# A change to a kernel

A Trainium2 kernel in raw Bass for eight cores. Each change is traced through the code before it is run; then its result is given, and at the end why.

## The inputs

From the reference program:

~~~python
kernel_name = 'mk_lm_tower_d2_tok_ids2048_r4_9e42ef'
~~~

The reference program's inputs, by name, type and shape, before any split over the cores:

~~~text
x: int32 [4, 512]
L0_tok_ts_w: float32 [129]
L0_tok_pos_w: float32 [1023]
L0_attn_wq_a: float32 [384, 512]
L0_attn_q_norm_w: float32 [384]
L0_attn_wq_b: float32 [3072, 384]
L0_attn_wkv_a: float32 [192, 512]
L0_attn_kv_norm_w: float32 [128]
L0_attn_wkv_b: float32 [4096, 128]
L0_attn_wo: float32 [512, 2048]
L0_ffn_w_gate_up: float32 [2816, 512]
L0_ffn_w_down: float32 [512, 1408]
L1_attn_wq: float32 [512, 512]
L1_attn_wk: float32 [512, 256]
L1_attn_wv: float32 [512, 256]
L1_attn_wo: float32 [512, 512]
L1_ffn_c_fc: float32 [512, 2048]
L1_ffn_c_proj: float32 [512, 2048]
~~~

## The kernel

This version passes the check below. Parts that the changes do not touch are left out, as marked.

~~~python
from contextlib import ExitStack
import numpy as np
import concourse.bass as bass
from concourse import mybir
F32 = mybir.dt.float32
F32R = mybir.dt.float32r
BF16 = mybir.dt.bfloat16
I32 = mybir.dt.int32
ALU = mybir.AluOpType
ACT = mybir.ActivationFunctionType
AX = mybir.AxisListType.X
P = 128
NCORES = 8
S = 512
# ... lines 15 to 19 left out
NH = 16
# ... lines 21 to 30 left out
PAIRS, HALVES, HALF = NH // 2, NH, S // 2
# ... lines 32 to 75 left out
def tower_kernel(nc, a, out):
    ctx = ExitStack()
    with ctx:
# ... lines 79 to 88 left out
        PS = ctx.enter_context(nc.psum_tensor("PS", [P, 8, 512], F32))
# ... lines 90 to 112 left out
        def barrier(eng, clears=False):
# ... lines 114 to 190 left out
        wh_ready = sem("wh_ready"); wl_ready = sem("wl_ready"); qp_ps = sem("qp_ps")
# ... lines 192 to 195 left out
        C_TURNED = PS[:, TURN_BANK0, QLORA:QLORA + LORA]
        def part(t, u, x):
            return t[:, u, x * SPAN:(x + 1) * SPAN]
        def w_load(eng, h):
            wq = a["wq_b"].rearrange("(h d) k -> h d k", h=NH)
            wkv = a["wkv_b"].rearrange("(h u d) k -> h d u k", h=NH, u=2)
            wot = a["woT"].rearrange("(h d) n -> h d n", h=NH)
            u = h % W0_AHEAD
            if h >= W0_AHEAD:
                eng.wait_ge(wvo_ps, h - W0_AHEAD + 1)
            eng.dma_start(WQN[:, u, :], wq[h, 0:P, :]).then_inc(w_loaded[u], 16)
            eng.dma_start(WKV[:, u, :, :], wkv[h]).then_inc(w_loaded[u], 16)
            eng.dma_start(WOT[:, u, :], wot[h]).then_inc(w_loaded[u], 16)
        def w_store(eng, h):
            eng.wait_ge(wqk_sb, h + 1)
            eng.dma_start(wqk_scr[h], WQKE[:, h % 2, :, :]).then_inc(wqk_out[h % 2], 16)
        def head_weights(eng, u, h):
            eng.dma_start(WQ[:, u, :, :], wqk_scr[h]).then_inc(wq_loaded[u], 16)
        def rope_weights(eng, p):
            eng.dma_start(WR[:, p % 2, :, :], a["wpe"][p].rearrange("(k p) c -> p k c", p=P)).then_inc(wr_loaded[p % 2], 16)
        def split_weights(eng, h):
            u = h % 2
            eng.wait_ge(wq_loaded[u], 16 * (h // 2 + 1))
            if h >= 2:
                eng.wait_ge(qn_ps, h - 1)
            eng.tensor_scalar(WH[:, u, :, :], WQ[:, u, :, :], 1.0, 1.0, ALU.mult, ALU.mult).then_inc(wh_ready, 1)
            eng.wait_ge(wh_ready, h + 1)
            eng.tensor_tensor(WL[:, u, :, :], WQ[:, u, :, :], WH[:, u, :, :].bitcast(F32), ALU.subtract)\
               .then_inc(wl_ready, 1)
        def split_rope_weights(eng, p):
            u = p % 2
            eng.wait_ge(wr_loaded[u], 16 * (p // 2 + 1))
            if p >= 2:
                eng.wait_ge(qp_ps, 2 * p - 2)
            eng.tensor_scalar(WRH[:, u, :, :], WR[:, u, :, :], 1.0, 1.0, ALU.mult, ALU.mult).then_inc(rh_ready, 1)
            eng.wait_ge(rh_ready, p + 1)
            eng.tensor_tensor(WRL[:, u, :, :], WR[:, u, :, :], WRH[:, u, :, :].bitcast(F32), ALU.subtract)\
               .then_inc(rl_ready, 1)
        def e_sync(eng):
            eng.dma_start(SML[:, :], a["small"]).then_inc(s_small, 16)
            for h in range(3):
                w_load(eng, h)
            eng.dma_start(POSW[:, :], bass.AP(a["pos_w"].tensor, 0, [[1, P], [1, S + D - P]])).then_inc(s_pos, 16)
            eng.dma_start(CST[:, :], a["consts"][:, 0:C_N]).then_inc(s_const, 16)
            w_load(eng, 3)
            eng.dma_start(WA[:, :, :], a["waT"].rearrange("(k p) n -> p k n", p=P)).then_inc(s_wa, 16)
            for h in range(NH):
                w_store(eng, h)
                if h + W0_AHEAD < NH:
                    w_load(eng, h + W0_AHEAD)
                if h == 6:
                    for p in range(2):
                        rope_weights(eng, p)
                    eng.dma_start(TRIG[:, :, :], a["consts"][:, C_ROPEQ:].rearrange("p (r n) -> p r n", r=2))\
                       .then_inc(trig_loaded, 16)
                if h == 8:
                    for u in range(2):
                        eng.wait_ge(wqk_out[u], 16)
                        head_weights(eng, u, u)
        def e_pool(eng):
            eng.memset(NHALF[:, :], -0.5).then_inc(s_pre, 1)
            eng.memset(ONES[:, :], 1.0).then_inc(s_pre, 1)
            def value_low(n):
                eng.wait_ge(hi_ready, HIS * (n + 1))
                f = OPS[:, :, n * P:(n + 1) * P]
                eng.tensor_tensor(f[:, VLO, :], CN[:, n % 2, :], f[:, VH, :].bitcast(F32), ALU.subtract).then_inc(vlo_ready, 1)
            def rstd(n):
                eng.wait_ge(ln_var_ready, n + 1)
                eng.tensor_tensor(LNS[:, LRSTD, n:n + 1], LNS[:, LSQ, n:n + 1], NHALF[:, 0:1], ALU.pow).then_inc(ln_ready, 1)
            def rms(n):
                eng.wait_ge(ssq_ready, 2 * n + 2)
                eng.tensor_scalar(MSQ[:, n, :], SSQ[:, n, :], 1e-6, 1.0, ALU.add, ALU.mult).then_inc(msq_ready, 1)
                eng.wait_ge(msq_ready, n + 1)
                eng.tensor_tensor(RMS[:, n, :], MSQ[:, n, :], NHALF[:, 0:2], ALU.pow).then_inc(rms_ready, 1)
            rstd(0)
            rstd(1)
            rms(0)
            value_low(0)
            rstd(2)
            rms(1)
# ... lines 276 to 284 stand in the diff
            value_low(3)
        def e_act(eng):
            def exponent(n):
                if n >= 2:
                    eng.wait_ge(mask_ready, (n - 1) * PASSES)
                for x in range(PARTS):
                    eng.wait_ge(expo_ready, PARTS * n + x + 1)
                    eng.activation(part(EXB, n % 2, x), part(BITS, n % 2, x), ACT.Relu, bias=-127.0).then_inc(exb_ready, 1)
            def weights(*heads):
                for h in heads:
                    u = h % 2
                    eng.wait_ge(wqk_ps, h + 1)
                    if h >= 2:
                        eng.wait_ge(wqk_out[u], 16 * (h // 2))
                    eng.activation(flat(WQKE[:, u, :, :]), PS[:, QK_BANK, 0:QLORA], ACT.Copy).then_inc(wqk_sb, 1)
                    eng.wait_ge(wvo_ps, h + 1)
                    eng.activation(head_out_weights(h), PS[:, VO_BANK, :], ACT.Copy, scale=KVW).then_inc(wvo_sb, 1)
            def xnt(n):
                eng.wait_ge(xt_ps, n + 1)
                if n >= 2:
                    eng.wait_ge(raw_ps, n - 1)
                eng.activation(flat(XNT[:, n % 2, :, :]), PS[:, XT_BANK0, :], ACT.Copy).then_inc(xt_ready, 1)
            def squares(n):
                eng.wait_ge(raw_ps, n + 1)
                eng.activation(SQ[:, n % 2, QLORA:], RAW_C, ACT.Square, scale=LORA ** -0.5,
                               accum_out=SSQ[:, n, 0:1]).then_inc(ssq_ready, 1)
                eng.activation(SQ[:, n % 2, 0:QLORA], RAW_Q, ACT.Square, scale=QLORA ** -0.5,
                               accum_out=SSQ[:, n, 1:2]).then_inc(ssq_ready, 1)
            def latents(n):
                eng.wait_ge(rms_ready, n + 1)
                if n >= 2:
                    eng.wait_ge(kt_ps, n - 1)
                    eng.wait_ge(vlo_ready, n - 1)
                eng.activation(CN[:, n % 2, :], RAW_C, ACT.Copy, scale=RMS[:, n, 0:1]).then_inc(latent_ready, 1)
                eng.activation(QL[:, n % 2, :], RAW_Q, ACT.Copy, scale=RMS[:, n, 1:2]).then_inc(latent_ready, 1)
# ... lines 320 to 322 left out
                eng.activation(f[:, KH, :], KP_TURNED, ACT.Copy).then_inc(hi_ready, 1)
                for k in range(QK):
                    eng.activation(f[:, QH + k, :], PS[:, TURN_BANK0, k * P:(k + 1) * P], ACT.Copy, scale=QNS[:, k:k + 1])\
                       .then_inc(hi_ready, 1)
                eng.activation(f[:, CH_, :], C_TURNED, ACT.Copy, scale=KVW).then_inc(hi_ready, 1)
                eng.activation(f[:, VH, :], CN[:, n % 2, :], ACT.Copy).then_inc(hi_ready, 1)
            eng.dma_start(XB[:, :], a["x"].to_broadcast([P, S])).then_inc(s_ids, 16)
            exponent(0)
            weights(0)
            exponent(1)
            weights(1)
            weights(2)
            exponent(2)
            weights(3)
            weights(4)
            xnt(0)
            exponent(3)
            squares(0)
            latents(0)
            weights(5)
            xnt(1)
            eng.wait_ge(qns_ready, 1)
            high(0)
            weights(6)
            squares(1)
            latents(1)
            weights(7)
            high(1)
            xnt(2)
            weights(8, 9)
# ... lines 353 to 368 stand in the diff
                for part in range(3):
                    src = TSC if part == 0 else TSR[:, part - 1, :]
                    eng.tensor_copy(TSH[:, part, :], src).then_inc(s_tab, 1)
                    eng.wait_ge(s_tab, k + 1)
                    eng.tensor_copy(TSF[:, part, :], TSH[:, part, :]).then_inc(s_tab, 1)
                    eng.wait_ge(s_tab, k + 2)
                    k += 2
                    if part < 2:
                        eng.tensor_tensor(TSR[:, part, :], src, TSF[:, part, :], ALU.subtract).then_inc(s_tab, 1)
                        k += 1
                        eng.wait_ge(s_tab, k)
                for part in range(3):
                    eng.tensor_tensor(TAB[:, part, :, :], ID32.unsqueeze(1).to_broadcast([P, PASSES, 32]),
                                      TSF[:, part, :].unsqueeze(2).to_broadcast([P, PASSES, 32]), ALU.mult).then_inc(s_tab, 1)
            def expo(n):
                if n >= 2:
                    eng.wait_ge(exb_ready, PARTS * (n - 1))
                for r in range(4):
                    eng.tensor_scalar(BITS[:, n % 2, r * S:(r + 1) * S].bitcast(F32), XB[:, :], EXTF[:, 4 * n + r:4 * n + r + 1],
                                      None, ALU.subtract).then_inc(diff_ready, 1)
                for x in range(PARTS):
                    eng.wait_ge(diff_ready, 4 * n + 4 // PARTS * (x + 1))
                    b = part(BITS, n % 2, x)
                    eng.tensor_scalar(b, b, 1, 24, ALU.logical_shift_left, ALU.logical_shift_right).then_inc(expo_ready, 1)
            def masks(n, q0, q1):
                for q in range(q0, q1):
                    if q == 0:
                        eng.wait_ge(exb_ready, PARTS * (n + 1))
                    if n:
                        eng.wait_ge(mask_used, (n - 1) * PASSES + q + 1)
# ... lines 399 to 433 left out
            def low(n):
                f = OPS[:, :, n * P:(n + 1) * P]
                eng.wait_ge(hi_ready, HIS * n + 1)
                eng.tensor_tensor(f[:, KLO, :], KP_TURNED, f[:, KH, :].bitcast(F32), ALU.subtract).then_inc(lo_ready, 1)
                eng.wait_ge(hi_ready, HIS * n + QK + 2)
                for k in range(QK):
                    eng.scalar_tensor_tensor(f[:, QLO + k, :], PS[:, TURN_BANK0, k * P:(k + 1) * P], QNS[:, k:k + 1],
                                             f[:, QH + k, :].bitcast(F32), ALU.mult, ALU.subtract).then_inc(lo_ready, 1)
                eng.scalar_tensor_tensor(f[:, CLO, :], C_TURNED, KVW, f[:, CH_, :].bitcast(F32),
                                         ALU.mult, ALU.subtract).then_inc(lo_ready, 1)
# ... lines 444 to 453 left out
            masks(0, 3, PASSES)
            masks(1, 0, 2)
            expo(2)
            add_pos(0)
            moments(0)
            masks(1, 2, 4)
            norm(0)
            masks(1, 4, PASSES)
            eng.wait_ge(s_const, 16)
            eng.tensor_copy(IDB[:, :], ident).then_inc(s_pre, 1)
            eng.tensor_copy(MASKB[:, :], CST[:, C_MASK:C_MASK + P]).then_inc(s_pre, 1)
            expo(3)
            masks(2, 0, 3)
            add_pos(1)
            moments(1)
            masks(2, 3, 5)
            norm(1)
            masks(2, 5, 7)
            rope_key(0)
            masks(2, 7, PASSES)
            masks(3, 0, 4)
            low(0)
            add_pos(2)
            moments(2)
            masks(3, 4, 6)
            norm(2)
            masks(3, 6, PASSES)
            rope_key(1)
            low(1)
            add_pos(3)
# ... lines 484 to 494 stand in the diff
                for h in heads:
                    u = h % W0_AHEAD
                    eng.wait_ge(w_loaded[u], 48 * (h // W0_AHEAD) + 48)
                    if h:
                        eng.wait_ge(wqk_sb, h)
                    for k in range(QK):
                        mm = eng.matmul(PS[:, QK_BANK, k * P:(k + 1) * P], WQN[:, u, k * P:(k + 1) * P], WKV[:, u, 0, :],
                                        start=True, stop=True)
                    mm.then_inc(wqk_ps, 1)
                    if h:
                        eng.wait_ge(wvo_sb, h)
                    eng.matmul(PS[:, VO_BANK, :], WKV[:, u, 1, :], WOT[:, u, :], start=True, stop=True).then_inc(wvo_ps, 1)
            def buckets(n, q0, q1):
                for q in range(q0, q1):
                    eng.wait_ge(mask_ready, n * PASSES + q + 1)
                    if q == 0 and n >= 2:
                        eng.wait_ge(h_ready, n - 1)
                    for part in range(3):
                        for r in range(4):
                            mm = eng.matmul(PS[32 * r:32 * r + 32, n % 2, :], TAB[:, part, q, :],
                                            MSK[:, q, r * S:(r + 1) * S],
                                            start=(q == 0 and part == 0), stop=(q == PASSES - 1 and part == 2))
                    mm.then_inc(mask_used, 1)
            def xt(n):
                eng.wait_ge(xn_ready, n + 1)
                if n:
                    eng.wait_ge(xt_ready, n)
                else:
                    eng.wait_ge(s_const, 16)
                for k in range(KT):
# ... lines 525 to 539 left out
            def turn(n):
                u = n % 2
                eng.wait_ge(kp_ready, 2 * n + 2)
                if n:
                    eng.wait_ge(lo_ready, n * LOS)
                eng.transpose(KP_TURNED, KP[:, u, :], ident)
                eng.wait_ge(latent_ready, 2 * n + 2)
                eng.transpose(C_TURNED, CN[:, u, :], ident)
                for k in range(QK):
                    mm = eng.transpose(PS[:, TURN_BANK0, k * P:(k + 1) * P], QL[:, u, k * P:(k + 1) * P], ident)
                mm.then_inc(kt_ps, 1)
            weights(0)
            eng.wait_ge(s_tab, 11)
            eng.wait_ge(s_pre, 2)
            buckets(0, 0, 3)
            weights(1)
            buckets(0, 3, PASSES)
            weights(2)
            buckets(1, 0, 2)
            weights(3)
            buckets(1, 2, PASSES)
            xt(0)
            weights(4)
            buckets(2, 0, 2)
            for k in range(KT - 1):
                raw(0, k)
                buckets(2, 2 + k, 3 + k)
            raw(0, KT - 1)
            weights(5)
            xt(1)
            buckets(2, KT + 1, PASSES)
            turn(0)
            weights(6)
            for k in range(KT):
                buckets(3, k, k + 1)
                raw(1, k)
            weights(7)
            buckets(3, KT, PASSES)
            turn(1)
            xt(2)
            weights(8, 9)
            raw(2, *range(KT))
            xt(3)
            weights(10)
# ... lines 584 to 596 stand in the diff
                step(n, n % 2, lambda d: 0 <= n + d < NT)
        CUT, RING = INTER // 2, 3
        arena_f = ExitStack()
        W1Q = sb("W1Q", [P, KT, ROWS1], BF16, arena_f, "right")
        W2Q = sb("W2Q", [P, IT, D], BF16, arena_f, "right")
        SW = sb("SW", [P, ROWS1 + ROWS2], F32, arena_f, "right")
        arena_q = ExitStack()
        FW = sb("FW", [P, RING, CUT], F32, arena_q, "right")
        FAM = sb("FAM", [P, T1 + 2 * T2], F32, arena_q, "right")
        FSC = sb("FSC", [P, 2, T1 + T2], F32, arena_q, "right")
        scale_scr = nc.dram_tensor("scale_scr", [2, ROWS1 + ROWS2], F32, kind="Internal").ap()
        fw_in = [sem("fw_in%d" % i) for i in range(RING)]
        fw_used = sem("fw_used"); fw_max = sem("fw_max"); fw_scale = sem("fw_scale"); fw_scr = sem("fw_scr")
        fw_rows = sem("fw_rows"); fw_mul = sem("fw_mul")
        NATURAL = T1 + 2 * T2
        TURNED = KT * 4 + IT
        PEAKS, SCALE_AT, MULS = 5, 6, 3
        MULS_AT = NH - TURNED // MULS
        def ring_cols(i):
            if i < NATURAL:
                return D if i < T1 else CUT
            return CUT if i - NATURAL < KT * 4 else D
        def ring_load(eng, i):
            if i >= RING:
                eng.wait_ge(fw_used, i - RING + 1)
            if i < T1:
                src = a["w_gate_up"].rearrange("(p t) k -> t p k", p=P)[i]
            elif i < NATURAL:
                t, c = divmod(i - T1, 2)
                src = a["w_down"].rearrange("(p t) k -> t p k", p=P)[t][:, c * CUT:(c + 1) * CUT]
# ... lines 627 to 718 left out
        with ExitStack() as ar:
            QPC = sb("QPC", [P, HALF], F32, ar)
            QPF = sb("QPF", [P, HALF], F32, ar)
# ... lines 722 to 763 left out
            eng.tensor_reduce(WSUM[:, :], sums, AX, ALU.add).then_inc(mean_ready, 1)
            eng.wait_ge(mean_ready, 1)
            eng.tensor_scalar(WSC[:, 0:2], WSUM[:, :], 1.0 / (D * FF), 1e-5, ALU.mult, ALU.max).then_inc(mean_ready, 1)
            eng.wait_ge(mean_ready, 2)
            eng.reciprocal(WSC[:, 2:4], WSC[:, 0:2]).then_inc(mean_ready, 1)
        def piece_round(eng, i):
            w, scale = GW[:, i % GRING, :], 2 + i // (PIECES // 2)
            eng.wait_ge(piece_in[i % GRING], 16 * (i // GRING + 1))
            if i == 0:
                eng.wait_ge(mean_ready, 3)
            eng.tensor_scalar(w, w, WSC[:, scale:scale + 1], MAGIC, ALU.mult, ALU.add).then_inc(piece_rounded, 1)
        def piece_cut(eng, i):
            w = GW[:, i % GRING, :]
            eng.wait_ge(piece_rounded, i + 1)
            eng.tensor_scalar(w, w, MAGIC - 1.0, MAGIC + 1.0, ALU.max, ALU.min).then_inc(piece_clipped, 1)
        def piece_out(eng, i):
            if i < PIECES // 2:
                q = CFQ[:, i // 2, (i % 2) * PIECE:(i % 2 + 1) * PIECE]
            else:
                k = 2 * (i - PIECES // 2)
                q = flat(CPQ[:, k:k + 2, :])
            eng.wait_ge(piece_clipped, i + 1)
            eng.activation(q, GW[:, i % GRING, :], ACT.Copy, bias=-MAGIC).then_inc(piece_used, 1)
        qn_hi = sem("qn_hi"); qp_prod = sem("qp_prod"); qp_sum = sem("qp_sum"); qp_hi = sem("qp_hi")
        qn_ready = sem("qn_ready"); qp_ready = sem("qp_ready")
        s_ps = sem("s_ps"); max_ready = sem("max_ready"); p_ready = sem("p_ready"); rs_ready = sem("rs_ready")
        pn_ready = sem("pn_ready"); pt_ps = sem("pt_ps"); pt_hi = sem("pt_hi"); pt_ready = sem("pt_ready")
        ot_ps = sem("ot_ps")
        ot_ready = sem("ot_ready"); ot_hi = sem("ot_hi"); vo_hi = sem("vo_hi")
        vo_ready = [sem("vo_ready_pool"), sem("vo_ready_vector")]; w_done = sem("w_done"); res_done = sem("res_done")
        SB, PTB, QB = 4, 6, 7
# ... lines 795 to 802 stand in the diff
            p, i = divmod(j, 2)
            return QPS[:, 2 * (p % 2) + e, i * HALF:(i + 1) * HALF]
        def rows_of(e):
            return slice(e * ROPE, (e + 1) * ROPE)
        def out_part(part):
            return slice(0, S) if part is None else slice(part * HALF, (part + 1) * HALF)
        def out_count(h, part):
            return h + 1 + (part or 0)
        def split_product(eng, out, lhs, rhs, start, stop, skip=False):
            eng.matmul(out, lhs[0], rhs[0], start=start, stop=False, skip_group_check=skip)
            eng.matmul(out, lhs[0], rhs[1], start=False, stop=False, skip_group_check=skip)
            return eng.matmul(out, lhs[1], rhs[0], start=False, stop=stop, skip_group_check=skip)
        def rope(eng, j):
            q = slice((j % 2) * HALF, (j % 2 + 1) * HALF)
            eng.wait_ge(qp_ps, j + 1)
            if j:
                eng.wait_ge(qp_ready, 2 * j)
            eng.tensor_tensor(QPC[:, :], rope_psum(j), TRIG[:, 0, q], ALU.mult).then_inc(qp_prod, 1)
            for r in range(0, P, ROPE // 2):
                other = r ^ (ROPE // 2)
                eng.tensor_tensor(QPF[other:other + ROPE // 2, :], rope_psum(j)[r:r + ROPE // 2, :],
                                  TRIG[r:r + ROPE // 2, 1, q], ALU.mult).then_inc(qp_prod, 1)
            eng.wait_ge(qp_prod, ROTATIONS * (j + 1))
            eng.tensor_tensor(QPF[:, :], QPF[:, :], QPC[:, :], ALU.add).then_inc(qp_sum, 1)
        def rope_low(eng, j):
            eng.wait_ge(qp_hi, 2 * j + 2)
            for e in range(2):
                eng.tensor_tensor(rope_stack(j, e)[rows_of(1 - e), :], QPF[rows_of(e), :],
                                  rope_stack(j, e)[rows_of(e), :].bitcast(F32), ALU.subtract).then_inc(qp_ready, 1)
        def rope_high(eng, j):
            eng.wait_ge(qp_sum, j + 1)
            for e in range(2):
                eng.activation(rope_stack(j, e)[rows_of(e), :], QPF[rows_of(e), :], ACT.Copy).then_inc(qp_hi, 1)
        def query_rope(eng, j):
            p, i = divmod(j, 2)
            q = slice(i * HALF, (i + 1) * HALF)
            eng.wait_ge(rl_ready, p + 1)
            for k in range(QK):
                mm = split_product(eng, rope_psum(j), (WRH[:, p % 2, k, :], WRL[:, p % 2, k, :]),
                                   (OPS[:, QH + k, q], OPS[:, QLO + k, q]), k == 0, k == QK - 1)
            mm.then_inc(qp_ps, 1)
        def weights_low(eng, h):
            u, (ready, count) = h % 2, vo_at(h)
            eng.wait_ge(vo_hi, h + 1)
            eng.tensor_tensor(VOL[:, u, :], head_out_weights(h), VOH[:, u, :].bitcast(F32), ALU.subtract).then_inc(ready, 1)
        def a_sync(eng):
            for h in range(NH):
                if h == 2:
                    for u in range(2):
                        eng.wait_ge(wqk_out[u], 16 * (NH // 2))
                if h >= 2:
                    eng.wait_ge(wl_ready, h - 1)
                    head_weights(eng, h % 2, h)
                if h % 2 == 0 and h // 2 + 2 < PAIRS:
                    eng.wait_ge(rl_ready, h // 2 + 1)
                    rope_weights(eng, h // 2 + 2)
                weight_sync(eng, h)
            weight_sync(eng, NH)
        def a_pool(eng):
            def normalise(h, u, i):
                eng.wait_ge(rs_ready, h * TT + i + 1)
                eng.tensor_scalar(PR[:, i, 0:(i + 1) * P], PR[:, i, 0:(i + 1) * P], RSUM[:, u, i:i + 1],
                                  1.0, ALU.mult, ALU.mult).then_inc(pn_ready, 1)
            for h in range(NH):
# ... lines 867 to 870 left out
                for i in head_muls(h):
                    weight_mul(eng, i)
                if h + 2 < NH:
                    split_weights(eng, h + 2)
                if h % 2 == 0 and h // 2 + 2 < PAIRS:
                    split_rope_weights(eng, h // 2 + 2)
            for n in range(2):
                rstd_pool(eng, n, MV, f_moments_ready, f_var_ready, f_rstd_ready)
                fx_norm_pool(eng, n)
        def a_dve(eng):
            def query_low(h, u):
                eng.wait_ge(qn_hi, h + 1)
                eng.tensor_tensor(QNL[:, u, :], PS[:, QB, :], QNH[:, u, :].bitcast(F32), ALU.subtract).then_inc(qn_ready, 1)
            def tile_max(h, u, i):
                bank, col = tile_at(u, i)
                eng.wait_ge(s_ps, h * 3 + max(i, 1))
                eng.tensor_reduce(NMX[:, u, i:i + 1], PS[:, bank, col:col + (i + 1) * P], AX, ALU.max, negate=True)\
                   .then_inc(max_ready, 1)
            def tile_recip(h, u, i):
                eng.wait_ge(p_ready, h * TT + i + 1)
                eng.reciprocal(RSUM[:, u, i:i + 1], SUM[:, u, i:i + 1]).then_inc(rs_ready, 1)
            def turned_low(h, u, i):
                eng.wait_ge(pt_hi, h * 3 + i)
                if i == 1:
                    eng.tensor_tensor(PTL[:, 0, 0:P], PS[:, PTB, 0:P], PTH[:, 0, 0:P].bitcast(F32), ALU.subtract)
                col = P if i == 1 else 0
                eng.tensor_tensor(PTL[:, 0:i + 1, i * P:(i + 1) * P],
                                  PS[:, PTB, col:col + (i + 1) * P].rearrange("p (k q) -> p k q", q=P),
                                  PTH[:, 0:i + 1, i * P:(i + 1) * P].bitcast(F32), ALU.subtract).then_inc(pt_ready, 1)
            def head_out(h, u, part=None):
# ... lines 901 to 908 stand in the diff
            for h in range(NH):
                u, more = h % 2, h + 1 < NH
                weight_dve(eng, h, 0)
                tile_max(h, u, 2)
                tile_recip(h, u, 0)
                tile_recip(h, u, 1)
                tile_recip(h, u, 2)
                if h:
                    head_out(h - 1, 1 - u)
                weight_dve(eng, h, 1)
                tile_max(h, u, 3)
                tile_recip(h, u, 3)
                weight_dve(eng, h, 2)
# ... lines 922 to 934 stand in the diff
                weight_dve(eng, h, 4)
                if not more:
                    head_out(h, u, 0)
                turned_low(h, u, 3)
                for j in range(halves_by(h), halves_by(h + 1)):
                    rope_low(eng, j)
                if more:
                    tile_max(h + 1, 1 - u, 0)
                    tile_max(h + 1, 1 - u, 1)
            for t in range(2):
                attention_residual(eng, t)
            head_out(NH - 1, 1, 1)
            for i in head_muls(NH - 1):
                weight_round(eng, i)
            fx_dve(eng, 0)
        def a_act(eng):
            def query_high(h, u):
                eng.wait_ge(qn_ps, h + 1)
                eng.activation(QNH[:, u, :], PS[:, QB, :], ACT.Copy).then_inc(qn_hi, 1)
            def turned_high(h, u, i):
                eng.wait_ge(pt_ps, h * 3 + i)
                if i == 1:
                    eng.activation(PTH[:, 0, 0:P], PS[:, PTB, 0:P], ACT.Copy)
                col = P if i == 1 else 0
                eng.activation(PTH[:, 0:i + 1, i * P:(i + 1) * P],
                               PS[:, PTB, col:col + (i + 1) * P].rearrange("p (k q) -> p k q", q=P), ACT.Copy).then_inc(pt_hi, 1)
            def tile_exp(h, u, i):
                bank, col = tile_at(u, i)
                if i == 0 and h:
                    eng.wait_ge(pt_ps, h * 3)
                eng.wait_ge(max_ready, h * TT + max(i, 1) + 1)
                eng.activation(PR[:, i, 0:(i + 1) * P], PS[:, bank, col:col + (i + 1) * P], ACT.Exp,
                               bias=NMX[:, u, i:i + 1], accum_out=SUM[:, u, i:i + 1]).then_inc(p_ready, 1)
            def weights_high(h, u):
                eng.activation(VOH[:, u, :], head_out_weights(h), ACT.Copy).then_inc(vo_hi, 1)
            def out_high(h, u, part=None):
                q = out_part(part)
                eng.wait_ge(ot_ps, out_count(h, part))
                eng.activation(OTH[:, u, q], PS[:, QB, q], ACT.Copy).then_inc(ot_hi, 1)
            query_high(0, 0)
            rope_high(eng, 1)
            for h in range(NH):
                u, more = h % 2, h + 1 < NH
                tile_exp(h, u, 0)
                tile_exp(h, u, 1)
                tile_exp(h, u, 2)
                if h:
                    out_high(h - 1, 1 - u)
                tile_exp(h, u, TT - 1)
                turned_high(h, u, 1)
# ... lines 985 to 992 stand in the diff
                    out_high(h, u, 0)
                for i in pieces[:1]:
                    sum_act(eng, i)
                turned_high(h, u, 3)
                for j in range(halves_by(h), halves_by(h + 1)):
                    rope_high(eng, j)
                for i in pieces[1:]:
                    sum_act(eng, i)
            out_high(NH - 1, 1, 1)
        def a_pe(eng):
            def query_latent(h, u):
                eng.wait_ge(wl_ready, h + 1)
                for k in range(QK):
                    mm = split_product(eng, PS[:, QB, :], (WH[:, u, k, :], WL[:, u, k, :]),
                                       (OPS[:, QH + k, :], OPS[:, QLO + k, :]), k == 0, k == QK - 1)
                mm.then_inc(qn_ps, 1)
            def scores(h, u, i):
                p, e = divmod(h, 2)
                eng.wait_ge(qp_ready, 2 * (2 * p + (1 if i == 1 else 2)))
                if i == 1:
                    eng.wait_ge(qn_ready, h + 1)
                    if h:
                        eng.wait_ge(p_ready, h * TT - 1)
                elif i == 2:
                    if h:
                        eng.wait_ge(p_ready, h * TT)
                else:
                    eng.wait_ge(p_ready, h * TT + 2)
                for r in ((0, 1) if i == 1 else (i,)):
                    w = (r + 1) * P
                    t = slice(r * P, w)
                    bank, col = tile_at(u, r)
                    o = PS[:, bank, col:col + w]
                    split_product(eng, o, (QNH[:, u, t], QNL[:, u, t]), (OPS[:, CH_, 0:w], OPS[:, CLO, 0:w]), True, False)
                    stack = QPS[:, 2 * (p % 2) + e, t]
                    eng.matmul(o, stack, OPS[:, KH, 0:w], start=False, stop=False)
                    eng.matmul(o, stack, OPS[:, KLO, 0:w], start=False, stop=False)
                    mm = eng.matmul(o[:, t], IDB[:, :], MASKB[:, :], start=False, stop=True)
                mm.then_inc(s_ps, 1)
            def turn(h, u, i):
                eng.wait_ge(pn_ready, h * TT + i + 1)
                if 3 * h + i > 1:
                    eng.wait_ge(pt_ready, h * 3 + i - 1)
                if i == 1:
                    eng.transpose(PS[:, PTB, 0:P], PR[:, 0, 0:P], ident)
                col = P if i == 1 else 0
                for k in range(i + 1):
                    mm = eng.transpose(PS[:, PTB, col + k * P:col + (k + 1) * P], PR[:, i, k * P:(k + 1) * P], ident)
                mm.then_inc(pt_ps, 1)
            def values(h, part=None):
                tokens = out_part(part)
                eng.wait_ge(pt_ready, h * 3 + (1 if part == 0 else 3))
                eng.wait_ge(qp_prod, ROTATIONS * halves_by(h + 1))
                tiles = range(tokens.stop // P)
                for k in tiles:
                    q = slice(max(tokens.start, k * P), tokens.stop)
                    mm = split_product(eng, PS[:, QB, q], (OPS[:, VH, k * P:(k + 1) * P], OPS[:, VLO, k * P:(k + 1) * P]),
                                       (PTH[:, k, q], PTL[:, k, q]), k == 0, k == tiles[-1])
                mm.then_inc(ot_ps, 1)
            def project(h, u, tiles, part=None):
                eng.wait_ge(ot_ready, out_count(h, part))
                eng.wait_ge(*vo_at(h))
                for t in tiles:
                    q = slice(t * P, (t + 1) * P)
                    mm = split_product(eng, PS[:, t, :], (OTH[:, u, q], OTL[:, u, q]), (VOH[:, u, :], VOL[:, u, :]),
# ... lines 1058 to 1067 stand in the diff
                if h:
                    values(h - 1)
                scores(h, u, 3)
                turn(h, u, 1)
                if more:
                    if h:
                        eng.wait_ge(ot_ready, h)
                    query_latent(h + 1, 1 - u)
                if h:
                    project(h - 1, 1 - u, (0, 1))
                turn(h, u, 2)
                for j in range(halves_by(h), halves_by(h + 1)):
                    eng.wait_ge(qn_ready, h + 2)
                    query_rope(eng, j)
                if h:
                    project(h - 1, 1 - u, (2, 3))
                if not more:
                    values(h, 0)
                turn(h, u, 3)
                if more:
                    scores(h + 1, 1 - u, 1)
            project(NH - 1, 1, (0, 1), 0)
            values(NH - 1, 1)
            project(NH - 1, 1, (2, 3), 1)
        CH = [(0, 512), (512, 512), (1024, 384)]
        KVH = NH // 2
        KC = KVH * HD
        KT1 = sb("KT1", [P, KVH, S], F32R)
        VB = sb("VB", [P, TT, KVH, HD + 1], F32)
        BXT = sb("BXT", [P, TT, KT, P], F32)
# ... lines 1098 to 1134 left out
        def rstd_pool(eng, n, moments, s_moments, s_v, s_rstd, rows=(LSQ, LRSTD, LNM)):
# ... lines 1136 to 1411 left out
        def f_pe(eng):
# ... lines 1413 to 1425 left out
            def turn(n, u, *pieces):
                eng.wait_ge(f_hidden_rounded, n + 1)
                if n >= 2:
                    eng.wait_ge(k_stacked, 2)
                for c in pieces:
                    if c == 2:
                        eng.wait_ge(f_hidden_turned, HTURNS * n + 1)
                    elif n:
                        eng.wait_ge(f_hidden_turned, HTURNS * n)
                    for k in range(4 * c, min(4 * c + 4, IT)):
                        mm = eng.transpose(PS[:, HT_BANK[c], k % 4 * P:(k % 4 + 1) * P], HR[:, u, k * P:(k + 1) * P], ident)
                    mm.then_inc(f_hidden_ps, 1)
# ... lines 1438 to 1446 left out
            def step(n, u, on):
# ... lines 1448 to 1455 left out
                if on(-2):
                    turn(n - 2, u, 2)
                    down(n - 2, u)
                if last:
                    turn(n - 1, 1 - u, 0, 1, 2)
# ... lines 1461 to 1472 left out
                if on(-1) and not last:
                    turn(n - 1, 1 - u, 0, 1)
# ... lines 1475 to 1512 left out
        def b_dve(eng):
# ... lines 1514 to 1530 left out
            def low(t, g):
                eng.wait_ge(b_high, 2 * t + g + 1)
                h = slice(g * NH // 2, (g + 1) * NH // 2)
                r = RS[:, t, :].rearrange("p (h d) -> p h d", d=HD)[:, h, :]
                eng.tensor_tensor(STK[:, h, 2:4, :], r.unsqueeze(2).to_broadcast([P, NH // 2, 2, HD]),
                                  STK[:, h, 0:2, :].bitcast(F32), ALU.subtract).then_inc(b_low, 1)
# ... lines 1537 to 1549 left out
            low(0, 0)
            low(0, 1)
            rotate(1)
            query_sum(1)
            low(1, 0)
            low(1, 1)
# ... lines 1556 to 1641 left out
        def b_pe(eng):
# ... lines 1643 to 1677 left out
            def turn(m):
                eng.wait_ge(b_exp_ready, 2 * m + 2)
                if m >= 1:
                    eng.wait_ge(b_turned0, m)
                    eng.wait_ge(b_turned1, m)
                for r in range(2):
                    for c in range(TT):
                        mm = eng.transpose(PS[:, 4 + r, c * P:(c + 1) * P], PE1[:, m % 3, r, c * P:(c + 1) * P], ident)
                mm.then_inc(b_turned_ps, 1)
# ... lines 1687 to 1698 left out
            for m in range(UN + LV):
                if m < UN:
                    scores(m)
                if LT <= m < UN + LT:
                    turn(m - LT)
# ... lines 1704 to 1737 left out
        def g_dve(eng):
# ... lines 1739 to 1748 left out
            def low(n):
                eng.wait_ge(g_high, n + 1)
                eng.tensor_tensor(GXL[:, n, :], PS[:, XT_BANK[n], :], GXH[:, n, :].bitcast(F32), ALU.subtract).then_inc(g_low, 1)
# ... lines 1752 to 1774 left out
            low(0)
            moments(1)
            norm(1)
            low(1)
# ... lines 1779 to 1847 left out
        def g_pe(eng):
# ... lines 1849 to 1864 left out
            def turn(n, c):
                eng.wait_ge(g_steps_ready, CHUNKS * n + c + 1)
                before = CHUNKS * n + c - 2
                if before >= 0:
                    eng.wait_ge(g_steps_turned[before // CHUNKS], before % CHUNKS + 1)
                else:
                    eng.wait_ge(g_low, QT)
                for k in range(4):
                    mm = eng.transpose(PS[:, TURN_BANK[c % 2], k * 64:(k + 1) * 64].bitcast(BF16),
                                       GQ[:, n, (4 * c + k) * P:(4 * c + k + 1) * P], IDB[:, :])
                mm.then_inc(g_steps_ps, 1)
# ... lines 1876 to 1891 left out
            turn(0, 0)
            turn(0, 1)
            up(1, CHUNKS - 1)
            for n in range(QT):
                if n:
                    turn(n, 0)
                    turn(n, 1)
                for c in range(CHUNKS):
                    proj(n, c)
                    if c + 2 < CHUNKS:
                        turn(n, c + 2)
# ... lines 1903 to 2006 left out
~~~

## The check

Each version is built for the chip and then run in the instruction-level simulator with its race detector on. The run must end, and the outputs must be finite and agree with the reference within bounds. A version can fail by a data race, a semaphore race, a deadlock, NaN or inf, wrong values, a read of memory that it has not written, or a refusal by the build. The simulator fills memory that was never written with NaN and refuses most reads of bytes that still belong to an earlier tile.

## Change 1, to the kernel above

~~~diff
--- before.py
+++ after.py
@@ -276,9 +276,9 @@
             value_low(1)
             rstd(3)
             split_rope_weights(eng, 0)
+            split_rope_weights(eng, 1)
             rms(2)
             value_low(2)
-            split_rope_weights(eng, 1)
             rms(3)
             for h in range(2):
                 split_weights(eng, h)
@@ -353,16 +353,17 @@
             squares(2)
             latents(2)
             xnt(3)
-            weights(10, 11)
+            weights(10)
             high(2)
-            weights(12)
+            weights(11)
             rope_high(eng, 0)
             squares(3)
+            weights(12)
+            latents(3)
+            rope_high(eng, 2)
             weights(13)
-            latents(3)
-            weights(14)
             high(3)
-            weights(15)
+            weights(14, 15)
         def e_dve(eng):
             def table_parts():
                 k = 0
@@ -484,11 +485,13 @@
             moments(3)
             norm(3)
             rope_key(2)
+            low(2)
             eng.wait_ge(trig_loaded, 16)
             rope(eng, 0)
-            low(2)
             rope_low(eng, 0)
+            rope(eng, 2)
             rope_key(3)
+            rope_low(eng, 2)
             low(3)
         def e_pe(eng):
             def weights(*heads):
@@ -584,13 +587,13 @@
             eng.wait_ge(h_ready, NT)
             eng.wait_ge(lo_ready, 2 * LOS)
             query_rope(eng, 0)
+            query_rope(eng, 2)
+            turn(2)
             weights(11)
-            turn(2)
-            weights(12)
             raw(3, *range(KT))
-            weights(13, 14)
+            weights(12, 13)
             turn(3)
-            weights(15)
+            weights(14, 15)
         arena_l.close()
         def pipeline(step, lag):
             for n in range(NT + lag):
@@ -795,8 +798,9 @@
         HALF_AHEAD, ROTATIONS = 3, 5
         def tile_at(u, i):
             return (SB + 1 - u, 0) if i == 2 else (SB + u, P if i == 1 else 0)
+        ROPE_HOME = (1, 2, 0)
         def rope_psum(j):
-            return PS[:, 1 + j if j < HALF_AHEAD else QB, 0:HALF]
+            return PS[:, ROPE_HOME[j] if j < HALF_AHEAD else QB, 0:HALF]
         def halves_by(h):
             return min(HALVES, HALF_AHEAD + h)
         def rope_stack(j, e):
@@ -901,8 +905,8 @@
                 q = out_part(part)
                 eng.wait_ge(ot_hi, out_count(h, part))
                 eng.tensor_tensor(OTL[:, u, q], PS[:, QB, q], OTH[:, u, q].bitcast(F32), ALU.subtract).then_inc(ot_ready, 1)
+            rope(eng, 1)
             query_low(0, 0)
-            rope(eng, 1)
             rope_low(eng, 1)
             tile_max(0, 0, 0)
             tile_max(0, 0, 1)
@@ -922,13 +926,9 @@
                 turned_low(h, u, 1)
                 if more:
                     query_low(h + 1, 1 - u)
-                if h == 0:
-                    rope(eng, HALF_AHEAD - 1)
                 if h >= VO_POOL:
                     weights_low(eng, h)
                 weight_dve(eng, h, 3)
-                if h == 0:
-                    rope_low(eng, HALF_AHEAD - 1)
                 turned_low(h, u, 2)
                 for j in range(halves_by(h), halves_by(h + 1)):
                     rope(eng, j)
@@ -985,8 +985,6 @@
                 if more:
                     query_high(h + 1, 1 - u)
                 weights_high(h, u)
-                if h == 0:
-                    rope_high(eng, HALF_AHEAD - 1)
                 pieces = head_sums(h)
                 turned_high(h, u, 2)
                 if not more:
@@ -1058,10 +1056,9 @@
                                        h == 0, h == NH - 1, skip=True)
                     if h == NH - 1:
                         mm.then_inc(w_done, 1)
+            query_rope(eng, 1)
             query_latent(0, 0)
-            query_rope(eng, 1)
             scores(0, 0, 1)
-            query_rope(eng, 2)
             for h in range(NH):
                 u, more = h % 2, h + 1 < NH
                 scores(h, u, 2)
~~~

### Trace

1. The hunks in order.
 - e_pool: `split_rope_weights(eng, 1)` moves ahead of `rms(2)`. Touches WR/WRH/WRL slot 1, rh_ready, rl_ready.
 - e_act: weights(11..15) are reordered around high, squares and latents, and `rope_high(eng, 2)` is added after `latents(3)`. Touches QPF, QPS, qp_sum, qp_hi.
 - e_dve: `low(2)` moves before the trig wait; `rope(eng, 2)` and `rope_low(eng, 2)` are added. Touches QPC, QPF, PS, QPS, qp_ps, qp_prod, qp_sum, qp_ready.
 - e_pe: `query_rope(eng, 2)` is added after `query_rope(eng, 0)`; turn(2), weights(11..15) and raw(3) are reordered.
 - rope_psum: banks become ROPE_HOME = (1, 2, 0) for j = 0, 1, 2, where they were 1, 2, 3.
 - a_dve: `rope(eng, 1)` moves ahead of `query_low(0, 0)`; the h == 0 calls rope(2) and rope_low(2) go.
 - a_act: the h == 0 call rope_high(2) goes.
 - a_pe: `query_rope(eng, 1)` moves ahead of `query_latent(0, 0)`; the later query_rope(2) goes.

2. Pool. split_rope_weights(1) has u = 1 and waits `wr_loaded[u], 16 * (p // 2 + 1)` = 16. The sync queue loads both p = 0 and p = 1 at h == 6, after w_store(6), which waits for wqk_sb >= 7. Can that wait hold back something that ACT needs to reach weights(6)? ACT's calls before weights(6) use latents(0) and high(0), fed by rms(0), which precedes the split on Pool. split_rope_weights(0) already stands here and needs the same h == 6 block. With p = 1, `if p >= 2` is false, and rh_ready >= 2 follows from Pool's own two increments. This closes.

3. PE, query_rope(0) then query_rope(2). For j = 2, p, i = divmod(2, 2) = (1, 0), q = 0:256, and the wait is `rl_ready, p + 1` = 2, which Pool supplies early. The OPS columns 0:256 are tiles 0 and 1, covered by `lo_ready, 2 * LOS`. The output is bank 0. The printed bucket writer of bank 0 is `PS[32 * r:32 * r + 32, n % 2, :]` for n = 0 and 2, and `eng.wait_ge(h_ready, NT)` stands in front, so the wait covers all tiles' h increments; the add_pos body is left out. PE is not blocked, and after its last matmul qp_ps goes 1, then 2.

4. PE, the reordered rest. turn(2) waits kp_ready 6, lo_ready 2*LOS and latent_ready 6. ACT issues latents(2) before xnt(3), weights(10), high(2). PE weights(11) now follows turn(2), and ACT weights(11) follows high(2), so the order agrees. raw(3) precedes PE weights(12), and ACT squares(3) precedes ACT weights(12). turn(3) needs lo_ready 3*LOS, given by low(2), now ahead of rope(0) on Vector. It also needs latents(3), which ACT issues after weights(12). PE issues weights(12, 13) before turn(3). At weights(13), PE needs wqk_sb 13, supplied by ACT weights(12). PE can therefore reach turn(3). No cycle here.

5. Vector, rope(0). The wait is `qp_ps, j + 1` = 1, met. `if j:` is false. It does one QPC product and four QPF products, r = 0, 32, 64, 96 (ROPE // 2 = 32, from ROTATIONS = 5), so qp_prod = 5, then qp_sum = 1. ACT rope_high(0) waits qp_sum >= 1 and raises qp_hi to 2. rope_low(0) waits `qp_hi, 2 * j + 2` = 2 and raises qp_ready by one for each e, to 2.

6. Vector, rope(2), the next call after rope_low(0). Its waits, unchanged by the diff:
 - `eng.wait_ge(qp_ps, j + 1)` asks for 3.
 - `if j: eng.wait_ge(qp_ready, 2 * j)` asks for 4.
 Do these counts still match an order of 0, 2, 1? The formulas take j as the position in the sequence. In the earlier order 0, 1, 2, rope(2) came third, with qp_ps 3 and qp_ready 4. Here it comes second. qp_ps stands at 2 from query_rope(0) and query_rope(2); qp_ready stands at 2.

7. Can anything raise qp_ps to 3 in time? The next increment is query_rope(1), first in a_pe. Whether PE could run on into a_pe without a barrier rests on lines that are left out. The question does not need them, because the second wait decides. qp_ready is incremented only by `.then_inc(qp_ready, 1)` in rope_low, which is issued on Vector. Before rope(2) the only call is rope_low(0), giving 2. rope_low(2) stands after rope(2) and rope_key(3) on Vector, and rope_low(1) is in a_dve, later in the same Vector program. Vector waits for an increment that only its own later instructions make, so 2 >= 4 never holds, whatever the other engines do.

8. A second stop on ACT. rope_high(2) waits `qp_sum, j + 1` = 3. Vector has given 1 from rope(0), and rope(2) would only give 2; the third sum is rope(1) in a_dve. Before that, Vector must run rope_low(2), which waits `qp_hi, 2 * j + 2` = 6, while ACT has given 2 and is itself stopped in rope_high(2). Even without step 7, ACT and Vector would hold each other here.

9. Downstream. ACT never reaches high(3), so Vector's low(3) could not complete either, and the remaining ACT weights(13) is not issued. PE then stops at the wait `wqk_sb, h` = 14 for weights(14), since only weights(0) to (12) were copied. The stall spreads to every engine fed by these.

10. Does an earlier fault come first? Up to the stall, bank 0 is written by query_rope(2) and has no rope reader, since rope(2) never starts. Bank 1 keeps its earlier use for j = 0. In rope(0), QPC and QPF follow the former pattern. The turned banks are guarded by lo_ready and kt_ps in turn and high; with turn(2) ahead of weights(11), weights writes QK_BANK and VO_BANK behind its own wqk_sb and wvo_sb waits. The numbers of those banks, and of the banks that raw uses, lie in left-out lines, so an overlap with bank 0 cannot be excluded from print alone, but nothing printed shows one. The a_ hunks are not reached on Vector.

11. Ranking. The certain fault is that Vector waits for qp_ready >= 4 in rope(2) with only 2 ever supplied ahead of it, on every schedule. The ACT wait on qp_sum >= 3 is a second impossible count. A bank race before the stall is only a possibility with no printed support. The forecast is a run that stops with engines waiting for ever.

Verdict before the run: it deadlocks (chance of passing: 2 in 100).

### Result

The version deadlocked.

~~~text
DeadlockException: Deadlock detected!
simulate(): machine quiescent with 8 timeline(s) still parked — deadlock:
  Core 0: DVE waits for PE, PE waits for DVE.
  Core 0: DVE is stuck at I-2203 (EventSemaphore, just before kernel.py:824): qp_ps (Sem155) is 2 and must be >= 3. PE I-4133 (Matmult, kernel.py:818) would add 1, but comes 26 instructions after I-4101, where PE is stuck; 13 more instructions would add to it.
  Core 0: PE is stuck at I-4101 (EventSemaphore, just before kernel.py:548): kp_ready (Sem140) is 6 and must be >= 8. DVE I-2217 (TensorTensor, kernel.py:433) would add 1, but comes 11 instructions after I-2203, where DVE is stuck; 1 more instruction would add to it.
  Core 0: PL is stuck at I-548 (TensorTensor, kernel.py:261): hi_ready (Sem142) is 18 and must be >= 24. ACT I-1186 (Activation, kernel.py:323) would add 1, but comes 5 instructions after I-1178, where ACT is stuck; 5 more instructions would add to it.
  Core 0: SP is stuck at I-150 (DMACopy, kernel.py:211): wqk_sb (Sem122) is 13 and must be >= 14. ACT I-1182 (Activation, kernel.py:299) would add 1, but comes 3 instructions after I-1178, where ACT is stuck; 2 more instructions would add to it.
  Core 0: ACT is stuck at I-1178 (Activation, kernel.py:839): qp_sum (Sem182) is 1 and must be >= 3. DVE I-2210 (TensorTensor, kernel.py:830) would add 1, but comes 6 instructions after I-2203, where DVE is stuck; 14 more instructions would add to it.
~~~

## Trying a fix

Steps 6 to 8 hold: DVE waits for qp_ps 3 at 2, ACT for qp_sum 3 at 1. Counts must follow issue order 0, 2, 1. The same slip frees WRH for pair 2 at qp_ps 2 and starts scores(0, 0, 2) at qp_ready 4, both before half 1.

~~~diff
--- before.py
+++ after.py
@@ -227,5 +227,5 @@
             eng.wait_ge(wr_loaded[u], 16 * (p // 2 + 1))
             if p >= 2:
-                eng.wait_ge(qp_ps, 2 * p - 2)
+                eng.wait_ge(qp_ps, rope_place(2 * p - 3) + 1)
             eng.tensor_scalar(WRH[:, u, :, :], WR[:, u, :, :], 1.0, 1.0, ALU.mult, ALU.mult).then_inc(rh_ready, 1)
             eng.wait_ge(rh_ready, p + 1)
@@ -800,4 +800,6 @@
             return (SB + 1 - u, 0) if i == 2 else (SB + u, P if i == 1 else 0)
         ROPE_HOME = (1, 2, 0)
+        def rope_place(j):
+            return (0, 2, 1)[j] if j < HALF_AHEAD else j
         def rope_psum(j):
             return PS[:, ROPE_HOME[j] if j < HALF_AHEAD else QB, 0:HALF]
@@ -819,7 +821,7 @@
         def rope(eng, j):
             q = slice((j % 2) * HALF, (j % 2 + 1) * HALF)
-            eng.wait_ge(qp_ps, j + 1)
+            eng.wait_ge(qp_ps, rope_place(j) + 1)
             if j:
-                eng.wait_ge(qp_ready, 2 * j)
+                eng.wait_ge(qp_ready, 2 * rope_place(j))
             eng.tensor_tensor(QPC[:, :], rope_psum(j), TRIG[:, 0, q], ALU.mult).then_inc(qp_prod, 1)
             for r in range(0, P, ROPE // 2):
@@ -827,13 +829,13 @@
                 eng.tensor_tensor(QPF[other:other + ROPE // 2, :], rope_psum(j)[r:r + ROPE // 2, :],
                                   TRIG[r:r + ROPE // 2, 1, q], ALU.mult).then_inc(qp_prod, 1)
-            eng.wait_ge(qp_prod, ROTATIONS * (j + 1))
+            eng.wait_ge(qp_prod, ROTATIONS * (rope_place(j) + 1))
             eng.tensor_tensor(QPF[:, :], QPF[:, :], QPC[:, :], ALU.add).then_inc(qp_sum, 1)
         def rope_low(eng, j):
-            eng.wait_ge(qp_hi, 2 * j + 2)
+            eng.wait_ge(qp_hi, 2 * rope_place(j) + 2)
             for e in range(2):
                 eng.tensor_tensor(rope_stack(j, e)[rows_of(1 - e), :], QPF[rows_of(e), :],
                                   rope_stack(j, e)[rows_of(e), :].bitcast(F32), ALU.subtract).then_inc(qp_ready, 1)
         def rope_high(eng, j):
-            eng.wait_ge(qp_sum, j + 1)
+            eng.wait_ge(qp_sum, rope_place(j) + 1)
             for e in range(2):
                 eng.activation(rope_stack(j, e)[rows_of(e), :], QPF[rows_of(e), :], ACT.Copy).then_inc(qp_hi, 1)
@@ -1007,5 +1009,5 @@
             def scores(h, u, i):
                 p, e = divmod(h, 2)
-                eng.wait_ge(qp_ready, 2 * (2 * p + (1 if i == 1 else 2)))
+                eng.wait_ge(qp_ready, 2 * (rope_place(2 * p + (0 if i == 1 else 1)) + 1))
                 if i == 1:
                     eng.wait_ge(qn_ready, h + 1)
~~~

rope(2) now asks for qp_ps 2 and qp_ready 2, rope_high(2) for qp_sum 2, and rope_low(2) for qp_hi 4; all are supplied ahead of them. Half 1 takes place 2, so scores(0, 0, 2) waits for qp_ready 6 and the pair 2 split for qp_ps 3. From j = 3 the places equal j. The remaining risk is a left-out user of bank 0 or a left-out count, which the deadlock may have hidden. Chance of passing: 84 in 100.

The patched version passed the check.

The run confirms the counts in issue order (not run on a chip). The patch cures the fault and gives up no overlap or hunk. "Steps 6 to 8 hold" is too wide: step 7's "the second wait decides" is false, as Vector stopped at the first. "both before half 1" fails for WRH: `split_weights(eng, 2)` precedes that split, and its qn_ps wait follows `query_rope(eng, 1)` on PE. No run tested these two edits alone.

## Why change 1 failed

The rule comes from the code: each threshold is a position in the issue order, because each semaphore only counts increments. Before the change the order was 0, 1, 2, so position and index agreed and `j + 1` was right.

The reported cycle needs PE's half too. The third qp_ps count comes from `query_rope(eng, 1)`, behind `turn(3)`. That turn waits for kp_ready, raised by `rope_key(3)`, which stands after `rope(eng, 2)` on Vector.

`scores(0, 0, 2)` was a second place (not run alone): `rope_low(2)` had already raised qp_ready to 4, and nothing printed held PE until `rope_low(1)`. The pair 2 split differs: its own count was too low for the new order, but Pool's earlier wait on qn_ps already covered `query_rope(1)`, so that edit only makes the count say what it means.

The cycle is in the program's own waits, so a chip would hang; the Trainium skill's page "Debugging Trainium Hangs" names an unsatisfiable set of waits as a cause.

The trace in hindsight. The trace's forecast was right, and step 6 decided it.

Step 4, "No cycle here", is false: `turn(3)` also waits for kp_ready >= 8, and that is PE's half of the cycle.

Step 7, "the second wait decides", does not describe the stop: its argument that qp_ready cannot reach 4 is sound, but Vector stopped at the first wait, on qp_ps. Step 11 repeats it with "Vector waits for qp_ready >= 4", a wait to which Vector never came.

Step 9, "PE then stops at the wait `wqk_sb, h` = 14", is false: PE stopped earlier, in `turn(3)`.

Step 8's wait of ACT on qp_sum is confirmed. Step 10's doubt over bank overlap rested on left-out lines; the patched version, which keeps bank 0 for j = 2, ran to the end without a race. The trace did not look at `scores`, whose threshold also assumed the old order.

To carry over. When units are issued out of index order, recount every wait whose threshold is computed from the index, on producer, consumer and buffer-reuse sides. Unless something earlier already covers the access, as Pool's wait on qn_ps does for the pair 2 split, the threshold must be at least the number of increments made, in the new order, up to and including the last one that the wait needs, and none of the increments that it counts may lie behind the wait itself.
